# A change to a kernel

A Trainium2 kernel in raw Bass. Each change is traced through the code before it is run; then its result is given, and at the end why.

## The inputs

From the reference program:

~~~python
kernel_name = 'mk_cond_seq_d2_seqx_r4_2e5cb8'
~~~

The reference program's inputs, by name, type and shape:

~~~text
x: float32 [2, 1024, 256]
cond_2048: float32 [2, 512]
mask_BxS_ff1: float32 [2, 1024]
mask_BxSx1_fk1: float32 [2, 1024, 1]
L0_cond_norm_w: float32 [256]
L0_cond_norm_b: float32 [256]
L0_cond_q_w: float32 [256, 256]
L0_cond_q_b: float32 [256]
L0_cond_k_w: float32 [256, 256]
L0_cond_k_b: float32 [256]
L0_cond_v_w: float32 [256, 256]
L0_cond_v_b: float32 [256]
L0_cond_emb_w: float32 [512, 512]
L0_cond_emb_b: float32 [512]
L0_cond_sb_norm_w: float32 [256]
L0_cond_sb_norm_b: float32 [256]
L0_cond_out_w: float32 [256, 256]
L0_cond_out_b: float32 [256]
L1_cond_ln_w: float32 [256]
L1_cond_ln_b: float32 [256]
L1_cond_Wq: float32 [256, 256]
L1_cond_bq: float32 [256]
L1_cond_Wk: float32 [256, 256]
L1_cond_bk: float32 [256]
L1_cond_Wv: float32 [256, 256]
L1_cond_bv: float32 [256]
L1_cond_W_emb: float32 [512, 512]
L1_cond_b_emb: float32 [512]
L1_cond_ln2_w: float32 [256]
L1_cond_ln2_b: float32 [256]
L1_cond_W_out: float32 [256, 256]
L1_cond_b_out: float32 [256]
~~~

## The kernel

This version passes the check below. Parts that the changes do not touch are left out, as marked.

~~~python
from contextlib import ExitStack
from dataclasses import dataclass
import numpy as np
import concourse.bass as bass
from concourse import mybir
@dataclass(frozen=True)
class Unit:
    bank: object
    ready: object
    ready_at: int
    done: object
    done_at: int
# ... lines 13 to 19 left out
):
    F32, F32R = mybir.dt.float32, mybir.dt.float32r
    ALU, ACT, AX = mybir.AluOpType, mybir.ActivationFunctionType, mybir.AxisListType
    B, T, D = x.shape
    P = 128
    NT = T // P
    KC = D // P
    HALF = 512
    NH = T // HALF
    H0, H1 = 16, 8
    DH0, DH1 = D // H0, D // H1
    GH = 4
    GC = GH * DH0
    HG = H0 // GH
    G = B * HG
    E = cond.shape[1]
    EC = E // P
    EPS = 1e-5
    BIG = 1e6
    PARTS = 2
    PIECES = 3
    TILE = P // 2
    ROW_MASK = PIECES * DH0
    ROW_MAX = ROW_MASK + PARTS
    ROWS = ROW_MAX + PARTS
    SLOTS = 3
    VW = DH0 + 1
    SUBS = G * NH
    STEPS = SUBS * NT
    QT = HALF // P
# ... lines 50 to 54 left out
    COL = dict(zip(names, np.concatenate([[0], np.cumsum(sizes)[:-1]]).astype(int).tolist()))
    LAYERS = 4 * B * NH
    NV, NV0 = sum(sizes), COL["sb_w"]
    ctx = ExitStack()
    with ctx:
        def sb(name, shape, dt=F32):
            return ctx.enter_context(nc.sbuf_tensor(name, shape, dt))
        def sem(name):
            return ctx.enter_context(nc.semaphore(name))
# ... lines 64 to 66 left out
        qs = sb("qs", [P, SLOTS, GH // 2, HALF], F32R)
        ks = sb("ks", [P, HG, GH // 2, T], F32R)
        vp = sb("vp", [P, B, NT, H0, VW])
        prob = sb("prob", [P, 2, GH, HALF])
# ... lines 71 to 75 left out
        wo0 = sb("wo0", [P, KC, D])
# ... lines 77 to 80 left out
        ones = sb("ones", [P, P], F32R)
        blocks = sb("blocks", [P, P])
        vecs = sb("vecs", [NV0, P])
        vecs2 = sb("vecs2", [NV - NV0, P])
# ... lines 85 to 88 left out
        stats = sb("stats", [P, LAYERS, QT, 6])
# ... lines 90 to 108 left out
        qsum = sb("qsum", [P, B, NT, H1, 1])
        rqsum = sb("rqsum", [P, B, NT, H1, 1])
        att = sb("att", [P, B, KC, P])
# ... lines 112 to 115 left out
        TD = NT * D
# ... lines 117 to 122 left out
        mrow = late[:, TD:TD + T]
        braw = late[:, 4 * TD:4 * TD + 3 * D].rearrange("p (r d) -> p r d", d=D)
        bhi = late[:, 4 * TD + 2 * E:4 * TD + 2 * E + 3 * D].rearrange("p (r d) -> p r d", d=D)
        embw = late[:, 0:2 * TD].rearrange("p (l e c) -> p l e c", l=2, e=EC)
        parts = late[:, 2 * TD:4 * TD].rearrange("p (s r n) -> p s r n", s=2, r=PARTS)
        sT = [ctx.enter_context(nc.psum_tensor(f"sT{i}", [P, 2 * HALF], F32)) for i in range(2)]
        single = [ctx.enter_context(nc.psum_tensor(f"bank{i}", [P, HALF], F32)) for i in range(4, 8)]
        B8 = [sT[i // 2][:, (i % 2) * HALF:(i % 2 + 1) * HALF] for i in range(4)] + [t[:, :] for t in single]
# ... lines 131 to 141 stand in the diff
        kinds = [(kind, b, h) for kind in ("in0", "mid0", "in1", "mid1") for b in range(B) for h in range(NH)]
        z_ready = {key: sem("z_%s_%d_%d" % key) for key in kinds}
        silu_ready = {key: sem("silu_%s_%d_%d" % key) for key in kinds if key[0][:3] == "mid"}
        hi_ready, neg_ready, csplit, crow_ready = (sem(n) for n in ("hi_ready", "neg_ready", "csplit", "crow_ready"))
        sT_ready, exp_done, pv_done, yT_ready, rden_ready = (sem(n) for n in ("sT_ready", "exp_done", "pv_done", "yT_ready", "rden_ready"))
        scond_ready, emb_ready, mod_step, mod_ready = (sem(n) for n in ("scond_ready", "emb_ready", "mod_step", "mod_ready"))
        kmax_ready, kexp_ready, rk_ready, qmax_ready, qsub_ready, qexp_ready, qsum_ready, rq_ready = (sem(n) for n in ("kmax_ready", "kexp_ready", "rk_ready", "qmax_ready", "qsub_ready", "qexp_ready", "qsum_ready", "rq_ready"))
        pro_ready, pro_act, pro_dve = sem("pro_ready"), sem("pro_act"), sem("pro_dve")
# ... lines 150 to 168 stand in the diff
            spot = 2 * first
            for key in keys:
                while spot in held or (key[0] not in SMALL and spot % 2 == 0):
                    spot += 1
                at[key] = spot
                spot += 1
            return (spot + 1) // 2
        layer_at = {}
        def layer_norm(kind, b, h, first):
            layer_at[kind, b, h] = first
            return put([("T", kind, b, h, kc) for kc in range(KC)], first + 3)
        def layer_end(kind, b, h, first):
            return put([(kind, b, 2 * h + i) for i in range(2)], first)
        def projections(b, h, first):
            first = put([("keys", b, h, kc) for kc in range(KC)], first)
            first = put([("queries", b, 2 * h + i) for i in range(2)], first)
            return put([("values", b, 2 * h + i) for i in range(2)], first)
        last = put([("T", "in0", 1, h, kc) for h in range(NH) for kc in range(KC)], 1)
        last = put([("emb", 0), ("emb", 1)], last)
        last = put([("qk", 1, 0, n) for n in range(NH)], last)
        last = put([("embT", 0), ("embT", 1)], last)
        last = put([("qk", 1, hg, n) for hg in range(1, HG) for n in range(NH)], last)
        last = put([("v", 1, s) for s in range(4)], last)
        for h in range(NH):
            last = layer_norm("mid0", 0, h, NT * HG * (h + 1) + 1)
            last = layer_end("out0", 0, h, last + 1)
            last = layer_norm("in1", 0, h, last)
            last = projections(0, h, last)
            if h == 0:
                put([("qT", 0, h, kc) for kc in range(KC)], last + 1)
        last = put([("kT", 0, i) for i in range(4)], max(last, at["keys", 0, 1, 1] // 2 + 4))
        last = put([("qT", 0, 1, kc) for kc in range(KC)], last)
        last = put([("att", 0, kc) for kc in range(KC)], last)
        last = put([("y1", 0, s) for s in range(4)], last)
        layer_norm("mid1", 0, 0, last)
        last = layer_norm("mid1", 0, 1, last)
        first = layer_end("out1", 0, 0, last + 1)
        first = layer_norm("mid0", 1, 0, max(first - 3, NT * HG * 3 + 1))
        last = layer_end("out1", 0, 1, last + 3)
# ... lines 208 to 243 stand in the diff
        def layer_before(key):
            same = [other for other in LNS[:LN[key]] if other[2] == key[2]]
            return same[-1] if same else None
        pro_first = [("T", "in0", 0, h, kc) for h in range(NH) for kc in range(KC)]
        pro_first += [("qk", 0, hg, n) for hg in range(3) for n in range(NH)]
        pro_rest = [("qk", 0, 3, n) for n in range(NH)] + [("v", 0, s) for s in range(4)]
        pe_beside, dve_beside = [], []
        for i in range(AHEAD):
            pe_beside.append(stream[i])
            if i % 4 == 3 and i // 4 < len(pro_rest):
                pe_beside.append(pro_rest[i // 4])
            if i == MAXES + 3:
                pe_beside.append(("neg", 0))
            dve_beside.append(stream[i])
            if i % 4 == 1 and 1 <= i // 4 <= NH:
                dve_beside.append(pro_rest[i // 4 - 1])
            if i == MAXES + 3:
                dve_beside.append(("neg", 0))
        b = B - 1
        end_order = [("T", "mid0", b, 1, kc) for kc in range(KC)] + [("out0", b, s) for s in (2, 3)]
# ... lines 264 to 272 left out
        act_end += [("values", b, s) for s in (2, 3)] + [key for key in end_order if key[0] in ("qT", "kT")]
        act_end += [("T", "mid1", b, h, kc) for h in range(NH) for kc in range(KC)]
        def dve_layer(kind, h):
            return [("stats", kind, b, h, i) for i in range(QT)] + [("aggr", kind, b, h), ("z", kind, b, h)]
        dve_end = dve_layer("mid0", 1)
        for s in (2, 3):
            dve_end += [("out0", b, s)] + [("stats", "in1", b, 1, 2 * s - QT + i) for i in range(2)]
        dve_end += [("aggr", "in1", b, 1), ("z", "in1", b, 1)] + [("keys", b, 1, kc) for kc in range(KC)] + [("queries", b, s) for s in (2, 3)]
        dve_end += [("qsum", b, 1), ("recips", b)] + [("att", b, kc) for kc in range(KC)]
        dve_end += [("y1", b, 0), ("y1", b, 1)] + dve_layer("mid1", 0) + [("y1", b, 2), ("y1", b, 3)] + dve_layer("mid1", 1)
        dve_end += [("out1", b, s) for s in range(4)]
        unit = {}
        def place(order, banks, ready, on_act, on_dve, done_act, done_dve, taken=None):
            nth = {key: i + 1 for seq in (on_act, on_dve) for i, key in enumerate(seq)}
            held = [None] * len(banks)
            for i, key in enumerate(order):
                j = i % len(banks)
                if taken is not None:
                    j = min(range(len(banks)), key=lambda x: -len(order) if held[x] is None else taken[held[x]])
                former, held[j] = held[j], key
# ... lines 293 to 313 stand in the diff
        def cell(m):
            return m // 4 % 2, m % 2, m // 8, m // 2 % 2
        def where(k):
            s, c = divmod(k, NT)
            return s, c
        def group(s):
            b, hg = s // (HG * NH), s % HG
            return b, s // HG % NH, hg, b * HG + hg
# ... lines 322 to 324 left out
        def loads(eng, name, src, n, dst, base, done):
            at_row = COL[name] - base
            eng.dma_start(dst[at_row:at_row + n, :], src.rearrange("(r p) -> r p", p=P)).then_inc(done, 16)
        @block.sync
        def _(sp):
            pair = NT // 4
            for i in range(4):
                sp.dma_start(xs[:, i * pair:(i + 1) * pair, :], tiles(x)[:, i * pair:(i + 1) * pair, :]).then_inc(x_in[i], 16)
            for kc in range(KC):
                for side, src in enumerate((q_w, k_w)):
                    sp.dma_start(wqk[:, kc, :, side * GC:(side + 1) * GC],
                                 src[kc * P:(kc + 1) * P, :].rearrange("p (g c) -> p g c", c=GC)).then_inc(wqk_in, 16)
            half = NT // 2
            for i in range(2):
                sp.dma_start(xs[:, NT + i * half:NT + (i + 1) * half, :], tiles(x)[:, NT + i * half:NT + (i + 1) * half, :]).then_inc(x_in[4 + i], 16)
            sp.dma_start(wv0[:, :, :], v_w.rearrange("(k p) c -> p k c", p=P)).then_inc(wv_in, 16)
# ... lines 341 to 376 stand in the diff
                for two in range(2):
                    sp.dma_start(qs[two * TILE + ROW_MAX:two * TILE + ROWS, s % SLOTS, :, :].rearrange("r c n -> r (c n)").bitcast(F32),
                                 crows[two * per:(two + 1) * per, s % 2, :]).then_inc(cmax_in, 16)
            def load_mrow(b):
                if b > 0:
                    last = unit["att", b - 1, KC - 1]
                    sp.wait_ge(last.ready, last.ready_at)
                sp.dma_start(mrow, mask1[b].rearrange("t o -> (t o)").partition_broadcast(P)).then_inc(mrow_in, 16)
            def store(b, half):
                last = unit["out1", b, half * 2 + 1]
                sp.wait_ge(last.done, last.done_at)
# ... lines 388 to 394 stand in the diff
            load_keys(1)
            load_queries(1)
# ... lines 397 to 415 stand in the diff
                    load_max(s + 1)
                if c == 0 and SLOTS <= s + 2 < SUBS:
# ... lines 418 to 430 stand in the diff
            sp.wait_ge(stored, 2 * B * 16)
        @block.gpsimd
        def _(pool):
# ... lines 434 to 440 stand in the diff
            pool.memset(vp[:, :, :, :, DH0:VW].rearrange("p b t h o -> p (b t h) o"), 1.0).then_inc(vone_ready, 1)
            pool.memset(blocks[:, :], 0.0).then_inc(blocks_ready, 1)
            for j in range(P // DH1):
                pool.wait_ge(blocks_ready, 1 + j)
                pool.memset(blocks[j * DH1:(j + 1) * DH1, j * DH1:(j + 1) * DH1], 1.0).then_inc(blocks_ready, 1)
            pool.wait_ge(blocks_ready, 1 + P // DH1)
            def source(kind, b, t):
                if kind == "mid0":
# ... lines 449 to 466 left out
            def add_bias(kind, b, row):
                for h in range(NH):
                    pool.wait_ge(z_ready[kind, b, h], QT)
                pool.tensor_tensor(xs[:, b * NT:(b + 1) * NT, :], xs[:, b * NT:(b + 1) * NT, :],
                                   bias_rows[:, row:row + 1, :].to_broadcast([P, NT, D]), op=ALU.add).then_inc(biased, 1)
            def mask_row(b):
                pool.wait_ge(mrow_in, 16 * (b + 1))
                pool.tensor_scalar(mrow, mrow, 1.0, BIG, op0=ALU.subtract, op1=ALU.mult).then_inc(mrow_ready, 1)
# ... lines 475 to 491 left out
        def _(act):
# ... lines 493 to 501 left out
            def take(key, ending=False):
# ... lines 503 to 515 left out
                if kind == "qexp":
# ... lines 517 to 522 left out
                if kind == "T":
                    name, bb, h, kc = key[1:]
                    scale, bias = mod(name, bb, kc)
                    if name[:3] == "mid" and kc == 0:
                        act.wait_ge(mod_ready, 2)
                    func = ACT.Silu if ending and name[:3] == "mid" else ACT.Identity
                    act.activation(hT[:, kc, h * HALF:(h + 1) * HALF], u.bank, func, scale=scale, bias=bias).then_inc(u.done, 1)
                elif kind == "qk":
# ... lines 531 to 537 stand in the diff
                        t = 2 * key[2] + i
                        last = act.activation(vp[:, b, t, :, 0:DH0], u.bank[:, i * D:(i + 1) * D].rearrange("p (h c) -> p h c", c=DH0), ACT.Copy,
                                              scale=col("mask0", b * NT + t))
                    last.then_inc(u.done, 1)
                elif kind == "emb":
                    act.activation(erow[:, key[1], :], u.bank[0:B, :], ACT.Copy).then_inc(u.done, 1)
                elif kind == "values":
                    for i in range(2):
                        t = 2 * key[2] + i
                        last = act.activation(v1[:, t, :], u.bank[:, i * D:(i + 1) * D], ACT.Copy, scale=col("mask1", b * NT + t))
                    last.then_inc(u.done, 1)
                elif kind == "kT":
                    i = key[2]
                    act.activation(kN[:, 2 * i:2 * i + 2, :].rearrange("p t d -> p (t d)"), u.bank, ACT.Copy).then_inc(u.done, 1)
# ... lines 552 to 577 stand in the diff
            act.wait_ge(cols_ready, 2)
            act.activation(scond[:, :, :], cols[:, COL["cond"]:COL["cond"] + B * EC], ACT.Silu).then_inc(scond_ready, 1)
            for key in pro_rest:
                take(key)
            def exponential(k, u):
                s, c = where(k)
                act.wait_ge(sT_ready, 2 * k + u + 1)
                if u == 0 and k >= 2:
                    act.wait_ge(pv_done, k - 1)
                act.activation(prob[:, c % 2, 2 * u:2 * u + 2, :].rearrange("p j n -> p (j n)"), sT[u][:, :], ACT.Exp).then_inc(exp_done, 1)
            def copy_values(s):
                act.wait_ge(pv_done, NT * (s + 1))
                act.activation(yT[:, s % 2, :], acc, ACT.Copy).then_inc(yT_ready, 1)
# ... lines 591 to 606 stand in the diff
        @block.tensor
        def _(pe):
            def hT_there(kind, b, h):
                key = (kind, b, h)
                if kind[:3] == "mid" and ("T", *key, 0) in whole:
                    pe.wait_ge(silu_ready[key], 1)
                else:
                    last = unit[("T", *key, KC - 1)]
                    pe.wait_ge(last.done, last.done_at)
            def by_rows(o, w, s, row=None):
                last = None
                for i in range(2):
                    tokens = slice((2 * s + i) * P, (2 * s + i + 1) * P)
                    for kc in range(KC):
                        last = pe.matmul(o[:, i * D:(i + 1) * D], hT[:, kc, tokens], w[:, kc, :], start=(kc == 0), stop=(kc == KC - 1 and row is None))
                    if row is not None:
                        last = pe.matmul(o[:, i * D:(i + 1) * D], ones[:, :], brow[:, row, :], start=False, stop=True)
                return last
            def fill(key):
                kind, u = key[0], unit[key]
                o, last = u.bank, None
                if u.former is not None:
                    pe.wait_ge(u.former.done, u.former.done_at)
                if kind == "max":
                    s, m = key[1:]
                    b, n, hg, g = group(s)
# ... lines 633 to 641 stand in the diff
                elif kind == "neg":
                    s = key[1]
                    pe.wait_ge(neg_ready, s + 1)
                    last = pe.transpose(o[0:PARTS * GH * QT, 0:P], cpieces[:, s % 2].rearrange("p a r c -> p (a r c)"), ident[:, :])
                elif kind == "y":
# ... lines 647 to 650 left out
                elif kind == "T":
# ... lines 652 to 655 left out
                elif kind == "qk":
                    b, hg, n = key[1:]
                    hT_there("in0", b, n)
                    if b == 0 and hg == 0 and n == 0:
# ... lines 660 to 662 left out
                elif kind == "v":
                    b, s = key[1:]
                    if b == 0 and s == 0:
                        pe.wait_ge(wv_in, 16)
                        pe.wait_ge(brow_ready, 2)
                    last = by_rows(o, wv0, s, 0)
                elif kind == "emb":
                    l = key[1]
                    if l == 0:
                        pe.wait_ge(embw_in, 16 * 2)
# ... lines 673 to 681 left out
                elif kind in ("out0", "out1"):
                    b, s = key[1:]
                    hT_there("mid0" if kind == "out0" else "mid1", b, s // 2)
                    if kind == "out0" and b == 0 and s == 0:
                        pe.wait_ge(wo_in, 16)
# ... lines 687 to 722 left out
            def scores(k, u):
                s, c = where(k)
                b, n, hg, g = group(s)
                if u == 0 and c == 0:
                    pe.wait_ge(cmax_in, 32 * (s + 1))
                if k > 0:
                    pe.wait_ge(exp_done, 2 * (k - 1) + u + 1)
                for two in range(2):
                    rows = slice(two * TILE, two * TILE + ROWS)
                    last = pe.matmul(sT[u][:, two * HALF:(two + 1) * HALF], ks[rows, hg, u, c * P:(c + 1) * P],
                                     qs[rows, s % SLOTS, u, :], start=True, stop=True)
                last.then_inc(sT_ready, 1)
            def values(k):
                s, c = where(k)
                b, n, hg, g = group(s)
                pe.wait_ge(exp_done, 2 * k + 2)
                if c == 0:
                    if s > 0:
                        pe.wait_ge(yT_ready, s)
                    else:
                        pe.wait_ge(acc_ready, 1)
                        pe.wait_ge(vone_ready, 1)
                    done = unit["v", b, 3]
                    pe.wait_ge(done.done, done.done_at)
                for u in range(2):
                    for two in range(2):
                        j = 2 * two + u
                        last = pe.matmul(acc[32 * j:32 * j + VW, :], vp[:, b, c, hg * GH + j, :], prob[:, c % 2, 2 * u + two, :],
                                         start=(c == 0), stop=(c == NT - 1), skip_group_check=True)
                last.then_inc(pv_done, 1)
            pe.wait_ge(vec_in, 16 * 5)
            pe.wait_ge(ident_ready, 2)
            pe.transpose(B8[7][:, 0:NV0], vecs[:, :], ident[0:NV0, 0:NV0]).then_inc(vecT_ready, 1)
            for key in pro_first:
                fill(key)
            pe.wait_ge(vec2_in, 16 * 11)
            pe.wait_ge(cols_ready, 1)
            pe.transpose(B8[7][:, NV0:NV], vecs2[:, :], ident[0:NV - NV0, 0:NV - NV0]).then_inc(vecT_ready, 1)
            pe.wait_ge(cols_ready, 2)
            for key in pe_beside:
                fill(key)
# ... lines 764 to 780 stand in the diff
            pe.wait_ge(exp_done, 2 * STEPS)
            pe.wait_ge(ring_dve, len(dve_order))
            pe.wait_ge(ring_act, len(act_order))
            for key in end_order:
                fill(key)
        @block.vector
        def _(dve):
            counted = []
            def source(kind, b, t):
                if kind == "mid0":
                    return y_all[:, b, t, :]
                return q1[:, t, :] if kind == "mid1" else xs[:, b * NT + t, :]
            def layer_stats(kind, b, h, i):
# ... lines 794 to 796 left out
                else:
                    former = {"mid0": ("y", (b * NH + h) * HG + HG - 1), "in1": ("out0", b, t // 2), "mid1": ("y1", b, t // 2)}[kind]
                    dve.wait_ge(unit[former].done, unit[former].done_at)
                dve.bn_stats(stats[:, L, i, :], source(kind, b, t)).then_inc(stat_ready, 1)
                counted.append((kind, b, h, i))
            def aggregate(kind, b, h):
                L = LN[kind, b, h]
                dve.wait_ge(stat_ready, len(counted))
                for i in range(QT):
                    dve.bn_aggr(mv[:, L, i, :], stats[:, L, i, :]).then_inc(aggr_ready, 1)
# ... lines 807 to 834 left out
            def take(key):
# ... lines 836 to 842 left out
                if kind == "qsum":
                    half = key[2]
                    t0, t1 = half * NT // 2, (half + 1) * NT // 2
                    dve.wait_ge(qexp_ready, 4 * b + 2 * half + 2)
# ... lines 847 to 849 left out
                if kind == "recips":
                    dve.wait_ge(qsum_ready, 2 * b + 2)
                    dve.reciprocal(rqsum[:, b], qsum[:, b]).then_inc(rq_ready, 1)
# ... lines 853 to 858 left out
                if kind == "max":
                    s, m = key[1:]
                    c, two, t, half = cell(m)
                    r = (two * 2 + c) * QT + t
                    dve.tensor_reduce(halfmax[:, s % 2, r, half:half + 1], o, axis=AX.X, op=ALU.max, negate=True).then_inc(u.done, 1)
                    if m == MAXES - 1:
# ... lines 865 to 867 left out
                        both = negmax[:, s % 2, :].rearrange("p (two c) -> p two c", two=2)
                        dve.tensor_copy(cpieces[:, s % 2, :, 0, :].bitcast(F32R), both).then_inc(csplit, 1)
                        dve.wait_ge(csplit, 2 * s + 2)
                        dve.tensor_tensor(cpieces[:, s % 2, :, 1, :].bitcast(F32R), both, cpieces[:, s % 2, :, 0, :], op=ALU.subtract).then_inc(neg_ready, 1)
                elif kind == "neg":
                    s = key[1]
                    if s >= 2:
                        dve.wait_ge(cmax_in, 32 * (s - 1))
                    dve.tensor_copy(crows[:, s % 2, :], o[0:PARTS * GH * QT, 0:P]).then_inc(u.done, 1)
                    dve.wait_ge(u.done, u.done_at)
                    dve.engine_nop().then_inc(crow_ready, 1)
                elif kind == "y":
                    s = key[1]
                    bb, n, hg, g = group(s)
                    src = o.rearrange("p (u c) -> p u c", c=32)
                    dve.reciprocal(rden[:, s % 2, :, :], src[:, :, DH0:DH0 + 1]).then_inc(rden_ready, 1)
                    dve.wait_ge(rden_ready, s + 1)
                    dst = y_all[:, bb, QT * n:QT * (n + 1), hg * GC:(hg + 1) * GC].rearrange("p t (j c) -> p t j c", c=DH0)
                    dve.tensor_tensor(dst, o.rearrange("p (t j c) -> p t j c", t=QT, c=32)[:, :, :, 0:DH0],
                                      rden[:, s % 2, :, :].rearrange("p (t j) o -> p t j o", t=QT).to_broadcast([P, QT, GH, DH0]), op=ALU.mult).then_inc(u.done, 1)
                elif kind == "qk":
                    hg, n = key[2:]
# ... lines 890 to 894 left out
                elif kind == "embT":
                    l = key[1]
                    dve.tensor_tensor(emb[:, l], o[:, 0:2 * KC * B].rearrange("p (o b) -> p o b", b=B), by_col(f"emb_b{l}", 2 * KC), op=ALU.add).then_inc(u.done, 1)
# ... lines 898 to 901 left out
                elif kind in ("out0", "out1"):
                    s = key[2]
                    if s == 0:
                        dve.wait_ge(biased, 1 + b + 2 * int(kind == "out1"))
                    xt = xs[:, b * NT + 2 * s:b * NT + 2 * s + 2, :]
                    dve.tensor_tensor(xt, xt, o.rearrange("p (t d) -> p t d", d=D), op=ALU.add).then_inc(u.done, 1)
                elif kind == "keys":
                    n, kc = key[2:]
                    if kc == 0 and n == 0:
                        dve.wait_ge(mrow_ready, b + 1)
                    c = COL["bk"] + kc
                    dve.scalar_tensor_tensor(out=kE[:, kc, n * HALF:(n + 1) * HALF], in0=o, scalar=cols[:, c:c + 1],
                                             in1=mrow[:, n * HALF:(n + 1) * HALF], op0=ALU.add, op1=ALU.add).then_inc(u.done, 1)
# ... lines 915 to 917 left out
                elif kind == "queries":
# ... lines 919 to 922 left out
                    dve.tensor_tensor(q1[:, 2 * s:2 * s + 2, :].rearrange("p t (h c) -> p (t h) c", c=DH1), heads(o), mx.to_broadcast([P, 2 * H1, DH1]), op=ALU.subtract).then_inc(u.done, 1)
                    dve.wait_ge(u.done, u.done_at)
                    dve.engine_nop().then_inc(qsub_ready, 1)
                elif kind == "att":
                    kc = key[2]
                    if kc == 0:
                        dve.wait_ge(rk_ready, b + 1)
                        dve.wait_ge(blocks_ready, 1 + P // DH1)
                    dve.scalar_tensor_tensor(out=att[:, b, kc, :], in0=o[:, 0:P], scalar=rksum[:, b, kc:kc + 1], in1=blocks[:, :],
                                             op0=ALU.mult, op1=ALU.mult).then_inc(u.done, 1)
                elif kind == "y1":
# ... lines 934 to 936 left out
                    dve.tensor_tensor(q1[:, 2 * s:2 * s + 2, :].rearrange("p t (h c) -> p (t h) c", c=DH1), heads(o),
                                      rqsum[:, b, 2 * s:2 * s + 2].rearrange("p t h o -> p (t h) o").to_broadcast([P, 2 * H1, DH1]), op=ALU.mult).then_inc(u.done, 1)
# ... lines 939 to 951 left out
            dve.tensor_copy(cols[:, 0:NV0], B8[7][:, 0:NV0]).then_inc(cols_ready, 1)
            normalise("in0", 0, 1)
            dve.wait_ge(braw_in, 16 * 6)
            dve.wait_ge(zero_ready, 1)
            dve.tensor_copy(brow[0:1, :, :], braw[0:1, :, :]).then_inc(brow_ready, 1)
            dve.tensor_copy(bhi[32:33, :, :].bitcast(F32R), braw[32:33, :, :]).then_inc(bhi_ready, 1)
            dve.wait_ge(bhi_ready, 1)
            dve.tensor_tensor(brow[32:33, :, :], braw[32:33, :, :], bhi[32:33, :, :], op=ALU.subtract).then_inc(brow_ready, 1)
            for key in pro_first:
                if key[0] == "qk":
                    take(key)
            dve.wait_ge(vecT_ready, 2)
            dve.tensor_copy(cols[:, NV0:NV], B8[7][:, NV0:NV]).then_inc(cols_ready, 1)
            for h in range(NH):
                for i in range(QT):
                    layer_stats("in0", 1, h, i)
# ... lines 968 to 981 stand in the diff
                take(key)
_INS = ["x", "cond_2048", "mask_BxS_ff1", "mask_BxSx1_fk1",
        "L0_cond_norm_w", "L0_cond_norm_b", "L0_cond_q_w", "L0_cond_q_b", "L0_cond_k_w", "L0_cond_k_b", "L0_cond_v_w", "L0_cond_v_b",
        "L0_cond_emb_w", "L0_cond_emb_b", "L0_cond_sb_norm_w", "L0_cond_sb_norm_b", "L0_cond_out_w", "L0_cond_out_b",
        "L1_cond_ln_w", "L1_cond_ln_b", "L1_cond_Wq", "L1_cond_bq", "L1_cond_Wk", "L1_cond_bk", "L1_cond_Wv", "L1_cond_bv",
        "L1_cond_W_emb", "L1_cond_b_emb", "L1_cond_ln2_w", "L1_cond_ln2_b", "L1_cond_W_out", "L1_cond_b_out"]
def kernel(**inputs):
# ... lines 989 to 992 left out
    for name in _INS:
        a = np.ascontiguousarray(inputs[name])
        arrays[f"in_{name}"] = a
        args.append(nc.dram_tensor(f"in_{name}", a.shape, mybir.dt.from_np(a.dtype), kind="ExternalInput").ap())
    shape = arrays["in_x"].shape
    args.append(nc.dram_tensor("out_x", shape, mybir.dt.float32, kind="ExternalOutput").ap())
# ... lines 999 to 1001 left out
~~~

## The check

Each version is built for the chip and then run in the instruction-level simulator with its race detector on. The run must end, and the outputs must be finite and agree with the reference within bounds. A version can fail by a data race, a semaphore race, a deadlock, NaN or inf, wrong values, a read of memory that it has not written, or a refusal by the build. The simulator fills memory that was never written with NaN and refuses most reads of bytes that still belong to an earlier tile. The race detector takes semaphore waits and drains, with what follows from them, as order. Queue order serves between TensorE's matmuls and transposes, except in the row-tile case below; on another engine it does not order a compute instruction's write after an earlier compute instruction's read, whatever the distance. It also counts as data races, when nothing orders them, two engines on one PSUM bank and 32-partition quadrant, reads included; two matmuls from different row tiles of one tiling mode into one bank and quadrant; and two Pool instructions in which different Q7 cores both read or both write the same 16 partitions, the cores being counted from each operand's start partition. A wait on an engine's compute instruction covers its earlier compute instructions. Most reads of SBUF or PSUM bytes last written under another tensor's name are refused, padding included.

## Change 1, to the kernel above

~~~diff
--- before.py
+++ after.py
@@ -131,11 +131,11 @@
         acc = B8[4]
         x_in = [sem(f"x_in{i}") for i in range(6)]
         vec_in, vec2_in, wqk_in, wv_in, row_in, wo_in, m16_in, embw_in, w1_in = (sem(n) for n in ("vec_in", "vec2_in", "wqk_in", "wv_in", "row_in", "wo_in", "m16_in", "embw_in", "w1_in"))
-        mrow_in, mask_out, fill_in, rows_in, braw_in, cmax_in, stored = (sem(n) for n in ("mrow_in", "mask_out", "fill_in", "rows_in", "braw_in", "cmax_in", "stored"))
+        mrow_in, mask_out, rows_in, braw_in, cmax_in, stored = (sem(n) for n in ("mrow_in", "mask_out", "rows_in", "braw_in", "cmax_in", "stored"))
         q_in = [sem(f"q_in{i}") for i in range(SLOTS)]
         k_in = [sem(f"k_in{i}") for i in range(HG)]
         parts_out = [sem(f"parts_out{i}") for i in range(2)]
-        ident_ready, half_ready, ones_ready, zero_ready, bhi_ready, brow_ready, blocks_ready, vone_ready, biased, mrow_ready = (sem(n) for n in ("ident_ready", "half_ready", "ones_ready", "zero_ready", "bhi_ready", "brow_ready", "blocks_ready", "vone_ready", "biased", "mrow_ready"))
+        ident_ready, half_ready, ones_ready, one_ready, zero_ready, bhi_ready, brow_ready, blocks_ready, vone_ready, biased, mrow_ready = (sem(n) for n in ("ident_ready", "half_ready", "ones_ready", "one_ready", "zero_ready", "bhi_ready", "brow_ready", "blocks_ready", "vone_ready", "biased", "mrow_ready"))
         vecT_ready, cols_ready, msplit, mparts_ready, acc_ready = (sem(n) for n in ("vecT_ready", "cols_ready", "msplit", "mparts_ready", "acc_ready"))
         stat_ready, aggr_ready, var_ready, sqrt_ready, pow_ready, shift_ready = (sem(n) for n in ("stat_ready", "aggr_ready", "var_ready", "sqrt_ready", "pow_ready", "shift_ready"))
         pow_first = sem("pow_first")
@@ -150,19 +150,16 @@
         ring_ready, ring_act, ring_dve = sem("ring_ready"), sem("ring_act"), sem("ring_dve")
         end_ready, end_act, end_dve = sem("end_ready"), sem("end_act"), sem("end_dve")
         mask_rows = nc.dram_tensor("mask_rows", [B, PARTS, T], F32, kind="Internal").ap()
-        stack_rows = nc.dram_tensor("stack_rows", [G, 2 * GH, ROW_MAX, T], F32, kind="Internal").ap()
+        stack_rows = nc.dram_tensor("stack_rows", [G, P, PIECES, T], F32, kind="Internal").ap()
         ON_ACT = {"T", "v", "values", "kT", "qT", "emb"}
         stream = [("max", s, m) for s in range(SUBS) for m in range(MAXES)]
         def maxima(k, p):
             at = AHEAD + 4 * k + 2 * p
             return stream[at:at + 2]
-        def later(at, by=1):
-            i = 2 * at[0] + at[1] + by
-            return i // 2, i % 2
         SMALL = {"T", "kT", "qT", "att", "embT"}
         at = {}
         for s in range(SUBS - 1):
-            at["y", s] = 2 * NT * (s + 1) + 1
+            at["y", s] = 2 * NT * (s + 1) + 2
             at["neg", s + 1] = 2 * NT * (s + 1) - 3
         def put(keys, first):
             held = set(at.values())
@@ -208,36 +205,38 @@
         first = layer_end("out0", 1, 0, first + 1)
         first = layer_norm("in1", 1, 0, first)
         projections(1, 0, max(first, last))
-        spots = [(k, p) for k in range(STEPS + 2) for p in range(2)]
-        pe_at, act_at, dve_at = ({spot: [] for spot in spots} for _ in range(3))
-        begins = {key: (i // 2, i % 2) for key, i in at.items()}
-        for key, spot in begins.items():
-            assert spot[0] < STEPS
-            pe_at[spot].append(key)
+        pe_at, act_at, dve_mid, dve_at = ({k: [] for k in range(STEPS + 2)} for _ in range(4))
+        begins = {key: i // 2 for key, i in sorted(at.items(), key=lambda item: item[1])}
+        for key, k in begins.items():
+            assert k < STEPS
+            pe_at[k].append(key)
             if key[0] == "qk":
-                act_at[spot].append(key)
-                dve_at[later(spot)].append(key)
+                act_at[k].append(key)
+                dve_mid[k + 1].append(key)
             elif key[0] in ON_ACT:
-                act_at[spot].append(key)
+                act_at[k].append(key)
             else:
-                dve_at[spot].append(key)
+                dve_at[k].append(key)
             if key[0] == "keys" and key[2] == NH - 1 and key[1] == 0:
-                act_at[later(spot, 2)].append(("kexp", key[1], key[3]))
+                act_at[k + 1].append(("kexp", key[1], key[3]))
             if key[0] == "queries":
-                act_at[later(spot)].append(("qexp", key[1], key[2]))
+                act_at[k + 1].append(("qexp", key[1], key[2]))
             if key[0] == "queries" and key[2] % 2:
-                dve_at[later(spot, 3)].append(("qsum", key[1], key[2] // 2))
-        dve_at[later(begins["values", 0, 3], 4)].append(("recips", 0))
+                dve_at[k + 2].append(("qsum", key[1], key[2] // 2))
+        dve_at[begins["values", 0, 3] + 2].append(("recips", 0))
         for (kind, b, h), k in layer_at.items():
             for i in range(QT):
-                dve_at[k, i // 2].append(("stats", kind, b, h, i))
-            dve_at[k + 1, 0].append(("aggr", kind, b, h))
+                (dve_mid if i < 2 else dve_at)[k].append(("stats", kind, b, h, i))
+            dve_mid[k + 1].append(("aggr", kind, b, h))
             if kind == "mid0" or (kind == "mid1" and h == 1):
-                spot = begins["T", kind, b, h, 1]
                 for hh in ([h] if kind == "mid0" else range(NH)):
-                    act_at[spot].append(("silu", kind, b, hh))
+                    act_at[begins["T", kind, b, h, 1]].append(("silu", kind, b, hh))
+        def dve_step(k):
+            if k >= STEPS:
+                return dve_mid[k] + dve_at[k]
+            return maxima(k, 0) + dve_mid[k] + maxima(k, 1) + dve_at[k]
         LNS = [("in0", b, h) for b in range(B) for h in range(NH)]
-        LNS += [key[1:] for spot in spots for key in dve_at[spot] if key[0] == "aggr"]
+        LNS += [key[1:] for k in range(STEPS + 2) for key in dve_step(k) if key[0] == "aggr"]
         on_pool = LNS[NH:]
         LNS += [("mid0", B - 1, 1), ("in1", B - 1, 1), ("mid1", B - 1, 0), ("mid1", B - 1, 1)]
         LN = {key: i for i, key in enumerate(LNS)}
@@ -293,21 +292,21 @@
                 unit[key] = Unit(banks[j], ready, i + 1, done_act if key[0] in ON_ACT else done_dve, nth[key], unit.get(former))
         pro_order = pro_first + pro_rest
         in_ring = [key for key in pe_beside if key[0] in ("max", "neg")]
-        for spot in spots:
-            in_ring += (maxima(*spot) if spot[0] < STEPS else []) + pe_at[spot]
+        for k in range(STEPS):
+            in_ring += maxima(k, 0) + maxima(k, 1) + pe_at[k]
         in_ring.append(("y", SUBS - 1))
         whole = set(in_ring)
         dve_order = [key for key in dve_beside if key in whole]
         act_order, taken = [], {key: i - len(dve_order) for i, key in enumerate(dve_order)}
-        for i, spot in enumerate(spots):
-            now = (maxima(*spot) if spot[0] < STEPS else []) + [key for key in dve_at[spot] if key in whole]
-            also = [key for key in act_at[spot] if key in whole and key[0] in ON_ACT]
+        for k in range(STEPS + 2):
+            now = [key for key in dve_step(k) if key in whole]
+            also = [key for key in act_at[k] if key in whole and key[0] in ON_ACT]
             for j, key in enumerate(now + also):
-                taken[key] = 16 * i + j
+                taken[key] = 16 * k + j
             dve_order += now
             act_order += also
         dve_order.append(("y", SUBS - 1))
-        taken["y", SUBS - 1] = 16 * len(spots)
+        taken["y", SUBS - 1] = 16 * (STEPS + 2)
         place(pro_order, B8[0:4], pro_ready, [key for key in pro_order if key[0] in ON_ACT], [key for key in pro_order if key[0] == "qk"], pro_act, pro_dve)
         place(in_ring, B8[5:8], ring_ready, act_order, dve_order, ring_act, ring_dve, taken)
         place(end_order, B8[0:8], end_ready, [key for key in act_end if key in end_order], [key for key in dve_end if key in end_order], end_act, end_dve)
@@ -341,36 +340,49 @@
             sp.wait_ge(mparts_ready, 1)
             for b in range(B):
                 sp.dma_start(mask_rows[b].rearrange("r (t p) -> t r p", p=P), mparts[b * NT:(b + 1) * NT, :, :]).then_inc(mask_out, 16)
-            sp.wait_ge(ones_ready, 1)
-            one = ones[0:PARTS, :].bitcast(F32).unsqueeze(1)
+            sp.wait_ge(one_ready, 1)
+            one = prob[0:PARTS, 0, 0:2, :].rearrange("r j n -> r (j n)").unsqueeze(1)
             for two in range(2):
                 rows = slice(two * TILE + ROW_MASK, two * TILE + ROW_MAX)
-                sp.dma_start(qs[rows, :, :, :].rearrange("r s c (a x) -> r (s c a) x", x=P).bitcast(F32), one.to_broadcast([PARTS, SLOTS * 2 * QT, P])).then_inc(rows_in, 16)
+                sp.dma_start(qs[rows, :, :, :].rearrange("r s c x -> r s (c x)").bitcast(F32), one.to_broadcast([PARTS, SLOTS, T])).then_inc(rows_in, 16)
                 rows = slice(two * TILE + ROW_MAX, two * TILE + ROWS)
-                sp.dma_start(ks[rows, :, :, :].rearrange("r s c (a x) -> r (s c a) x", x=P).bitcast(F32), one.to_broadcast([PARTS, HG * 2 * NT, P])).then_inc(rows_in, 16)
+                sp.dma_start(ks[rows, :, :, :].rearrange("r g c x -> r (g c) x").bitcast(F32), one.to_broadcast([PARTS, HG * 2, T])).then_inc(rows_in, 16)
             sp.wait_ge(mask_out, 16 * B)
-            for b in range(B):
-                sp.dma_start(stack_rows[b * HG:(b + 1) * HG, GH:2 * GH, ROW_MASK:ROW_MAX, :].rearrange("g x r n -> g x (r n)"),
-                             mask_rows[b].rearrange("r n -> (r n)").unsqueeze(0).unsqueeze(0).to_broadcast([HG, GH, PARTS * T])).then_inc(fill_in, 16)
+            for two in range(2):
+                rows = slice(two * TILE + ROW_MASK, two * TILE + ROW_MAX)
+                sp.dma_start(ks[rows, :, :, :].rearrange("r g c x -> r (g c) x").bitcast(F32), mask_rows[0].unsqueeze(1).to_broadcast([PARTS, HG * 2, T])).then_inc(rows_in, 16)
+            for at_row in (0, 32):
+                for i, src in enumerate((v_b, bq, bv)):
+                    sp.dma_start(braw[at_row:at_row + 1, i, :], src.rearrange("(o d) -> o d", o=1)).then_inc(braw_in, 16)
+            for name, src, n in (("sb_w", sb_norm_w, KC), ("sb_b", sb_norm_b, KC),
+                                 ("emb_b0", emb_b, 2 * KC), ("ln_w", ln_w, KC), ("ln_b", ln_b, KC), ("bk", bk, KC),
+                                 ("ln2_w", ln2_w, KC), ("ln2_b", ln2_b, KC), ("emb_b1", b_emb, 2 * KC),
+                                 ("cond", cond.rearrange("b e -> (b e)"), B * EC), ("mask1", mask1.rearrange("b t o -> (b t o)"), B * NT)):
+                loads(sp, name, src, n, vecs2, NV0, vec2_in)
             def store_parts(g):
                 last = unit["qk", g // HG, g % HG, NH - 1]
                 sp.wait_ge(last.done, last.done_at)
-                for xs_of, r, piece in ((slice(0, 2 * GH), 0, 0), (slice(0, GH), 1, 0), (slice(GH, 2 * GH), 2, 0), (slice(0, GH), 2, 1), (slice(GH, 2 * GH), 1, 1)):
-                    sp.dma_start(stack_rows[g, xs_of, r * DH0:(r + 1) * DH0, :], parts[xs_of.start * DH0:xs_of.stop * DH0, g % 2, piece, :]).then_inc(parts_out[g % 2], 16)
+                for side, both, single in ((1, 0, 2), (0, 1, 0)):
+                    rows = slice(side * GC, (side + 1) * GC)
+                    sp.dma_start(stack_rows[g, rows, both:both + 2, :], parts[rows, g % 2, :, :]).then_inc(parts_out[g % 2], 16)
+                    sp.dma_start(stack_rows[g, rows, single, :], parts[rows, g % 2, 0, :]).then_inc(parts_out[g % 2], 16)
             def load_keys(g):
                 if g >= HG:
                     sp.wait_ge(sT_ready, 2 * NT * (g + 1))
-                sp.wait_ge(parts_out[g % 2], 16 * 5 * (g // 2 + 1))
+                sp.wait_ge(parts_out[g % 2], 16 * 4 * (g // 2 + 1))
                 for two in range(2):
-                    sp.dma_start(ks[two * TILE:two * TILE + ROW_MAX, g % HG, :, :].bitcast(F32),
-                                 stack_rows[g, GH + 2 * two:GH + 2 * two + 2, :, :].rearrange("c r n -> r c n")).then_inc(k_in[g % HG], 16)
+                    src = stack_rows[g, GC + two * GC // 2:GC + (two + 1) * GC // 2, :, :].rearrange("(c p) r n -> (p r) c n", c=2)
+                    sp.dma_start(ks[two * TILE:two * TILE + ROW_MASK, g % HG, :, :].bitcast(F32), src).then_inc(k_in[g % HG], 16)
+                    if g >= HG:
+                        sp.dma_start(ks[two * TILE + ROW_MASK:two * TILE + ROW_MAX, g % HG, :, :].bitcast(F32),
+                                     mask_rows[g // HG].unsqueeze(1).to_broadcast([PARTS, 2, T])).then_inc(k_in[g % HG], 16)
             def load_queries(s):
                 b, n, hg, g = group(s)
                 if s >= SLOTS:
                     sp.wait_ge(sT_ready, 2 * NT * (s - SLOTS + 1))
                 for two in range(2):
-                    sp.dma_start(qs[two * TILE:two * TILE + ROW_MASK, s % SLOTS, :, :].bitcast(F32),
-                                 stack_rows[g, 2 * two:2 * two + 2, 0:ROW_MASK, n * HALF:(n + 1) * HALF].rearrange("c r n -> r c n")).then_inc(q_in[s % SLOTS], 16)
+                    src = stack_rows[g, two * GC // 2:(two + 1) * GC // 2, :, n * HALF:(n + 1) * HALF].rearrange("(c p) r n -> (p r) c n", c=2)
+                    sp.dma_start(qs[two * TILE:two * TILE + ROW_MASK, s % SLOTS, :, :].bitcast(F32), src).then_inc(q_in[s % SLOTS], 16)
             def load_max(s):
                 sp.wait_ge(crow_ready, s + 1)
                 per = PARTS * GH * QT // 2
@@ -388,7 +400,6 @@
                 at_tile = b * NT + half * NT // 2
                 sp.dma_start(tiles(out)[:, at_tile:at_tile + NT // 2, :], xs[:, at_tile:at_tile + NT // 2, :]).then_inc(stored, 16)
             store_parts(0)
-            sp.wait_ge(fill_in, 16 * B)
             load_keys(0)
             load_queries(0)
             store_parts(1)
@@ -397,19 +408,19 @@
             store_parts(2)
             load_keys(2)
             load_queries(2)
-            sp.dma_start(wo0[:, :, :], out_w.rearrange("(k p) c -> p k c", p=P)).then_inc(wo_in, 16)
+            store_parts(3)
+            load_keys(3)
+            for i, src in enumerate((emb_w, W_emb)):
+                sp.dma_start(embw[:, i], src.rearrange("(e p) c -> p e c", p=P)).then_inc(embw_in, 16)
+            load_max(0)
             for i, src in enumerate((out_b, b_out)):
                 sp.dma_start(bias_rows[:, i, :], src.partition_broadcast(P)).then_inc(row_in, 16)
-            for i, src in enumerate((emb_w, W_emb)):
-                sp.dma_start(embw[:, i], src.rearrange("(e p) c -> p e c", p=P)).then_inc(embw_in, 16)
-            store_parts(3)
-            load_keys(3)
+            sp.dma_start(wo0[:, :, :], out_w.rearrange("(k p) c -> p k c", p=P)).then_inc(wo_in, 16)
             for i, src in enumerate((Wq, Wk, Wv, W_out)):
                 sp.dma_start(w1[:, i], src.rearrange("(k p) c -> p k c", p=P)).then_inc(w1_in, 16)
-            load_max(0)
             for k in range(STEPS):
                 for g in range(HG, G):
-                    if k == begins["qk", 1, g % HG, 1][0] + 2:
+                    if k == begins["qk", 1, g % HG, 1] + 2:
                         store_parts(g)
                 s, c = where(k)
                 if c == NT - 2 and s + 1 < SUBS:
@@ -418,13 +429,13 @@
                     load_queries(s + 2)
                 if c == 0 and HG <= s - 1 < G:
                     load_keys(s - 1)
-                if k == begins["embT", 1][0] + 2:
+                if k == begins["embT", 1] + 2:
                     sp.wait_ge(emb_ready, 2)
                     load_mrow(0)
-                if k == begins["att", 0, 1][0] + 2:
+                if k == begins["att", 0, 1] + 2:
                     load_mrow(1)
                 for half in range(2):
-                    if k == begins["out1", 0, 2 * half + 1][0] + 2:
+                    if k == begins["out1", 0, 2 * half + 1] + 2:
                         store(0, half)
             for half in range(2):
                 store(B - 1, half)
@@ -434,7 +445,9 @@
             pool.memset(ident[:, :], 0.0).then_inc(ident_ready, 1)
             pool.memset(neghalf[:, :], -0.5)
             pool.memset(ones[:, :].bitcast(F32), 1.0).then_inc(ones_ready, 1)
+            pool.memset(prob[0:PARTS, 0, 0:2, :], 1.0).then_inc(one_ready, 1)
             pool.wait_ge(ident_ready, 1)
+            pool.wait_ge(one_ready, 1)
             pool.affine_select(out=ident[:, :], in_=ident[:, :], compare_op=ALU.not_equal, fill=1.0, base=0,
                                pattern=[[-1, P]], channel_multiplier=1).then_inc(ident_ready, 1)
             pool.memset(brow[:, :, :].bitcast(F32), 0.0).then_inc(zero_ready, 1)
@@ -531,7 +544,7 @@
                     hg, n = key[2], key[3]
                     g = b * HG + hg
                     if g >= 2 and n == 0:
-                        act.wait_ge(parts_out[g % 2], 16 * 5 * (g // 2))
+                        act.wait_ge(parts_out[g % 2], 16 * 4 * (g // 2))
                     act.activation(parts[:, g % 2, 0, n * HALF:(n + 1) * HALF].bitcast(F32R), u.bank, ACT.Identity, bias=col("qk_b", hg)).then_inc(hi_ready, 1)
                 elif kind == "v":
                     for i in range(2):
@@ -552,26 +565,18 @@
                 elif kind == "qT":
                     n, kc = key[2:]
                     act.activation(qT[:, kc, n * HALF:(n + 1) * HALF], u.bank, ACT.Copy).then_inc(u.done, 1)
-            def rows(name, src, n, first=False):
-                loads(act, name, src, n, vecs if first else vecs2, 0 if first else NV0, vec_in if first else vec2_in)
+            def rows(name, src, n):
+                loads(act, name, src, n, vecs, 0, vec_in)
             act.dma_start(m16[:, :], mask0.rearrange("b (t p) -> (b t) p", p=P)).then_inc(m16_in, 16)
-            rows("norm_w", norm_w, KC, True)
-            rows("norm_b", norm_b, KC, True)
+            rows("norm_w", norm_w, KC)
+            rows("norm_b", norm_b, KC)
             for side, src in enumerate((q_b, k_b)):
                 act.dma_start(vecs[COL["qk_b"]:COL["qk_b"] + HG, side * GC:(side + 1) * GC],
                               src.rearrange("(g c) -> g c", c=GC)).then_inc(vec_in, 16)
-            rows("mask0", mask0.rearrange("b t -> (b t)"), B * NT, True)
+            rows("mask0", mask0.rearrange("b t -> (b t)"), B * NT)
             for h in range(NH):
                 act.wait_ge(var_ready, h + 1)
                 act.activation(rstd[:, h, :], var[:, h, :], ACT.Sqrt).then_inc(sqrt_ready, 1)
-            for at_row in (0, 32):
-                for i, src in enumerate((v_b, bq, bv)):
-                    act.dma_start(braw[at_row:at_row + 1, i, :], src.rearrange("(o d) -> o d", o=1)).then_inc(braw_in, 16)
-            for name, src, n in (("sb_w", sb_norm_w, KC), ("sb_b", sb_norm_b, KC),
-                                 ("emb_b0", emb_b, 2 * KC), ("ln_w", ln_w, KC), ("ln_b", ln_b, KC), ("bk", bk, KC),
-                                 ("ln2_w", ln2_w, KC), ("ln2_b", ln2_b, KC), ("emb_b1", b_emb, 2 * KC),
-                                 ("cond", cond.rearrange("b e -> (b e)"), B * EC), ("mask1", mask1.rearrange("b t o -> (b t o)"), B * NT)):
-                rows(name, src, n)
             act.wait_ge(cols_ready, 1)
             for key in pro_first:
                 take(key)
@@ -591,16 +596,13 @@
             for k in range(STEPS):
                 s, c = where(k)
                 exponential(k, 0)
-                for key in act_at[k, 0]:
-                    take(key)
+                exponential(k, 1)
                 if c == 0 and s > 0:
                     copy_values(s - 1)
-                exponential(k, 1)
-                for key in act_at[k, 1]:
+                for key in act_at[k]:
                     take(key)
-            for spot in spots[2 * STEPS:]:
-                for key in act_at[spot]:
-                    take(key)
+            for key in act_at[STEPS] + act_at[STEPS + 1]:
+                take(key)
             copy_values(SUBS - 1)
             for key in act_end:
                 take(key, True)
@@ -633,9 +635,9 @@
                     c, two, t, half = cell(m)
                     if m == 0:
                         if s == 0:
-                            pe.wait_ge(rows_in, 16 * 4)
+                            pe.wait_ge(rows_in, 16 * 6)
                         if n == 0:
-                            pe.wait_ge(k_in[hg], 32 * (b + 1))
+                            pe.wait_ge(k_in[hg], 32 + 64 * b)
                         pe.wait_ge(q_in[s % SLOTS], 32 * (s // SLOTS + 1))
                     rows = slice(two * TILE, two * TILE + ROW_MAX)
                     last = pe.matmul(o, qs[rows, s % SLOTS, c, t * P:(t + 1) * P], ks[rows, hg, c, half * HALF:(half + 1) * HALF], start=True, stop=True)
@@ -764,17 +766,15 @@
             for key in pro_order[-4:]:
                 pe.wait_ge(unit[key].done, unit[key].done_at)
             for k in range(STEPS):
+                for key in maxima(k, 0):
+                    fill(key)
                 scores(k, 0)
-                for key in maxima(k, 0):
+                scores(k, 1)
+                for key in maxima(k, 1):
                     fill(key)
                 if k > 0:
                     values(k - 1)
-                for key in pe_at[k, 0]:
-                    fill(key)
-                scores(k, 1)
-                for key in maxima(k, 1):
-                    fill(key)
-                for key in pe_at[k, 1]:
+                for key in pe_at[k]:
                     fill(key)
             values(STEPS - 1)
             fill(("y", SUBS - 1))
@@ -968,14 +968,8 @@
                 aggregate("in0", 1, h)
             for key in dve_beside:
                 take(key)
-            for k in range(STEPS):
-                for p in range(2):
-                    for key in maxima(k, p):
-                        take(key)
-                    for key in dve_at[k, p]:
-                        take(key)
-            for spot in spots[2 * STEPS:]:
-                for key in dve_at[spot]:
+            for k in range(STEPS + 2):
+                for key in dve_step(k):
                     take(key)
             take(("y", SUBS - 1))
             for key in dve_end:
~~~

### Trace

1. The hunks in order.
   - Semaphores: `fill_in` is removed and `one_ready` is added.
   - `stack_rows` becomes [G, P, PIECES, T]. `later` is removed. `at["y", s]` moves from `+ 1` to `+ 2`.
   - The schedule is keyed by step k instead of (k, p). DVE gets two lists, `dve_mid` and `dve_at`, joined by `dve_step`.
   - `in_ring`, `dve_order`, `act_order` and `taken` are rebuilt from these lists.
   - SP: the ones source is now `prob`, the mask rows go straight into `ks`, `braw` and `vecs2` loads move here from ACT, and each group is stored with 4 DMAs. `fill_in` waits are gone, the weight loads are reordered, and `begins[...]` loses its `[0]`.
   - Pool: a memset of `prob[0:PARTS, 0, 0:2, :]` with `one_ready`, plus a wait on it.
   - ACT: the `parts_out` multiplier is 4, the loads are gone, and both exponentials come before `copy_values` and `act_at[k]`.
   - PE: waits `rows_in` 96 and `k_in` `32 + 64 * b`. The step order is maxima, both scores, maxima, values, `pe_at[k]`.
   - DVE: loops over `dve_step(k)`.

2. Shapes. GC is 64 (two sides fill 128 partitions), so DH0 = 16, D = 256, HG = 4; ROW_MASK = 48, ROW_MAX = 50, ROWS = 52. The two row halves per 1024 tokens give NT = 8 and NH = 2. `one` is [2, 1, 1024]. The destinations are [2, 3, 1024] for `qs` and [2, 8, 1024] for `ks`, and they match the broadcasts.

3. Does the new layout keep the products? The load `(c p) r n -> (p r) c n` gives row 3p + r for both q and k, and the p and r strides (3T and T) merge into 48 rows. On the k side `both = 0, single = 2` gives hi, lo, hi. On the q side `both = 1, single = 0` gives hi, hi, lo. The contraction is hi·hi + hi·lo + lo·hi, as before with rows permuted alike. Values are preserved.

4. Counts. `store_parts` issues 4 DMAs, and both waiters use 16*4. For g = 6, ACT waits for `parts_out[0]` at 192, which is groups 0, 2 and 4 complete, before `parts` is rewritten. `rows_in` receives 2 + 2 + 2 DMAs = 96. `k_in[hg]` receives 32 for batch 0 and 64 more for batch 1, so 96 matches `32 + 64 * b`. `braw_in` gets 6 DMAs and `vec2_in` gets 11. All agree.

5. Is `prob` a race? Pool writes the ones, and SP waits `one_ready` before the DMA reads them. The first `exponential(0, 0)` overwrites `prob[:, 0, 0:2]` after `sT_ready`. PE posts that only after `pe.wait_ge(rows_in, 16 * 6)` at the first max, so the reads have landed. Closed.

6. Mask rows in `ks[48:50]` for batch 1 are written after `sp.wait_ge(sT_ready, 2 * NT * (g + 1))`. For g = 4 that covers sub 4, the last user of slot 0 in batch 0. The DRAM read follows the `mask_out` wait on SP. Closed.

7. Step order on PE and ACT. `scores(k, u)` waits for exp(k-1, u). `exponential(k, 0)` waits `pv_done` k-1, issued in PE step k-1. `copy_values(s-1)` at step 8s waits for values(8s-1), which PE issues in step 8s after both scores. `y` for s comes in `pe_at` at step 8(s+1)+1, after the copy. No cycle among these two.

8. Ring banks. With a `T` and a `qk` at the end of step k, the next maxima take the banks of the last max and of `T`. The `qk` bank is released by DVE in `dve_mid[k + 1]`, after two maxima that fit in the other two banks. No cycle here.

9. The `neg` for s+1 sits at spot 16(s+1)-3, so step 8s+6, after both maxima of that step. The neg in `pe_beside` at i = 35 implies AHEAD of at least 36, so the last max needed is already issued. Closed.

10. Does any DVE item now come before the item it waits for? The line `layer_norm("mid0", 0, h, NT * HG * (h + 1) + 1)` gives `layer_at["mid0", 0, 0]` = 8*4*1+1 = 33. New code appends stats i = 0, 1 by `(dve_mid if i < 2 else dve_at)[k]`, so they land in `dve_mid[33]`. `layer_stats` for mid0 takes `former = ("y", (b * NH + h) * HG + HG - 1)` = ("y", 3) and executes `dve.wait_ge(unit[former].done, unit[former].done_at)`.

11. Where is ("y", 3)? `at["y", 3]` = 2*8*4+2 = 66, so `begins` is 33. It is neither `qk` nor in `ON_ACT`, so it goes to `dve_at[33]`. `dve_step(33)` is `maxima(33, 0) + dve_mid[33] + maxima(33, 1) + dve_at[33]`. The stats therefore precede two maxima and the `y` take in DVE program order.

12. Who can satisfy the wait? `place` gives a non-ACT ring key `done_dve` = `ring_dve`, with `done_at` = `nth[key]`, its position in `dve_order`. In `dve_order`, y 3 comes after at least the two keys of `maxima(33, 1)`. Each DVE ring take adds one, and the printed increments of `ring_dve` are all on DVE. At the stats wait the semaphore stands at least 3 short, and every missing increment belongs to an instruction behind that wait on the same queue.

13. Was this ordered before? The old spot was 65, hence (32, 1), while the stats were in (33, 0). The change of `+ 1` to `+ 2` moves y into the stats' step and behind them. For h = 1 the numbers are 65 against 130//2 = 65, the same inversion. No symbol value rescues it: both are NT*HG*(h+1)+1.

14. Consequence: DVE stops in step 33 with `maxima(33, 1)` unconsumed. PE then waits on ring banks, ACT on `sT_ready`, and SP on later counts. Lines 794 to 796 are left out, but the printed `else` branch names mid0 explicitly.

15. Weighing: layout, counts and the `prob` reuse hold. The self-wait of DVE on ("y", 3) holds on every schedule and comes before any output store. The forecast is a hang at that wait.

Verdict before the run: it deadlocks (chance of passing: 3 in 100).

### Result

The version deadlocked.

~~~text
DeadlockException: Deadlock detected!
simulate(): machine quiescent with 54 timeline(s) still parked — deadlock:
  core 0 I-188: parked on SemWait { wait: SyncWait { sync_type: semaphore, id: 180, ant_name: Some("crow_ready"), wait_mode: sem_ge_imm, wait_value: Some(6), wait_reg: None }, receive_overhead_ns: 0 }
  core 0 I-2330: parked on SemWait { wait: SyncWait { sync_type: semaphore, id: 203, ant_name: Some("ring_dve"), wait_mode: sem_ge_imm, wait_value: Some(193), wait_reg: None }, receive_overhead_ns: 29 }
  core 0 I-333: parked on SemWait { wait: SyncWait { sync_type: semaphore, id: 148, ant_name: Some("var_ready"), wait_mode: sem_ge_imm, wait_v
~~~

## Trying a fix

Steps 10 to 13 found it; the cut message's `ring_dve` wait for 193 is likely this stop. A repair must put `y` a step before its `mid0` stats. Restoring `+ 1` does so for every s and returns `y` to an odd spot.

~~~diff
--- before.py
+++ after.py
@@ -160,5 +160,5 @@
         at = {}
         for s in range(SUBS - 1):
-            at["y", s] = 2 * NT * (s + 1) + 2
+            at["y", s] = 2 * NT * (s + 1) + 1
             at["neg", s + 1] = 2 * NT * (s + 1) - 3
         def put(keys, first):
~~~

`y` 3, 7 and 11 now begin in steps 32, 64 and 96, before the stats of steps 33, 65 and 97 or later. PE fills `y` after `values(k - 1)`, and ACT's `copy_values` needs only scores and values issued earlier, so no new cycle appears. The spots equal those of the passing kernel. The remaining risk is a race or ring-bank fault in the later steps, which the hang hid. Chance of passing: 85 in 100.

The patched version passed the check.

The run confirms that the hang is gone and that nothing behind it fails the check; the patched version was not run on a chip. The patch cures the order and gives up the change's one-step delay of `y`. "A repair must put `y` a step before" is too strong: `dve_at[33]` lists `y` before later-appended stats, so sending the `mid0` stats there would also order them; this was not run. The cut message names no engine, and PE also waits on `ring_dve` for its ring banks, so the wait for 193 need not be DVE's own.

## Why change 1 failed

The rule that decides comes from the code: an in-order queue cannot pass a wait fed only from behind it. The Trainium skill's PSUM page calls VectorE's queue strict FIFO, so a chip would hang too (not run).

The trace in hindsight. The forecast was right. Steps 10 to 12 decided it and hold, and step 13 explained the earlier safety. Step 13 stopped at batch 0: `NT * HG * 3 + 1` = 97 meets y 11 at spot 194, also step 97, if the `max` picks it; the same patched line covers it. Step 9 inferred AHEAD from the neg placement, and step 14 noted that lines 794 to 796 are left out. The patched version leaves the layout, `prob` reuse and count changes of steps 3 to 6 untouched, so its pass supports those closures in the simulator. It supports the ring order of steps 7 to 9 with `y` at its earlier spot.

To carry over. When a static schedule merges half-step slots into whole steps or moves a producer or its consumer, compute for each consumer on the same in-order engine whether its producer is still issued earlier, including the order of the lists within one step.
